# A change to a kernel

A Trainium2 kernel in raw Bass. Each change is traced through the code before it is run; then its result is given, and at the end why.

## The inputs

From the reference program:

~~~python
kernel_name = 'mk_perceiver_d4_seqx_r4_0a58b2'
~~~

The reference program's inputs, by name, type and shape:

~~~text
x: float32 [1, 128, 256]
ctx_768: float32 [1, 12544, 192]
mask_BxS2_bf1: bool [1, 12544]
L0_xattn_Wq: float32 [256, 256]
L0_xattn_Wk: float32 [192, 256]
L0_xattn_Wv: float32 [192, 256]
L0_xattn_Wo: float32 [256, 256]
L0_attn_W_qkv: float32 [768, 256]
L0_attn_b_qkv: float32 [768]
L0_attn_W_out: float32 [256, 256]
L0_attn_b_out: float32 [256]
L0_attn_W_gate: float32 [256, 256]
L0_attn_b_gate: float32 [256]
L0_attn_scale_gain: float32 [11, 16]
L0_attn_W_qscale: float32 [11, 16]
L0_attn_identity_bypass: float32 [16]
L0_ffn_gate_w: float32 [8, 256]
L0_ffn_w_gate: float32 [8, 1024, 256]
L0_ffn_w_up: float32 [8, 1024, 256]
L0_ffn_w_down: float32 [8, 256, 1024]
L1_xattn_Wq: float32 [256, 256]
L1_xattn_bq: float32 [256]
L1_xattn_Wk: float32 [192, 256]
L1_xattn_bk: float32 [256]
L1_xattn_Wv: float32 [192, 256]
L1_xattn_bv: float32 [256]
L1_xattn_Wo: float32 [256, 256]
L1_xattn_bo: float32 [256]
L1_attn_w_qkv: float32 [256, 768]
L1_attn_wo: float32 [256, 256]
L1_attn_lambda_q1: float32 [16]
L1_attn_lambda_q2: float32 [16]
L1_attn_lambda_k1: float32 [16]
L1_attn_lambda_k2: float32 [16]
L1_attn_norm_w: float32 [16, 16]
L1_ffn_router_w: float32 [8, 256]
L1_ffn_w1: float32 [8, 1024, 256]
L1_ffn_b1: float32 [8, 1024]
L1_ffn_w2: float32 [8, 256, 1024]
L1_ffn_b2: float32 [8, 256]
L2_xattn_Wq: float32 [256, 256]
L2_xattn_bq: float32 [256]
L2_xattn_Wk: float32 [192, 256]
L2_xattn_bk: float32 [256]
L2_xattn_Wv: float32 [192, 256]
L2_xattn_bv: float32 [256]
L2_xattn_Wo: float32 [256, 256]
L2_xattn_bo: float32 [256]
L2_attn_wq: float32 [256, 256]
L2_attn_wk: float32 [256, 256]
L2_attn_wv: float32 [256, 256]
L2_attn_wo: float32 [256, 256]
L2_ffn_Ws: float32 [256, 8]
L2_ffn_bs: float32 [8]
L2_ffn_W1: float32 [8, 256, 1024]
L2_ffn_b1: float32 [8, 1024]
L2_ffn_W2: float32 [8, 1024, 256]
L2_ffn_b2: float32 [8, 256]
L3_xattn_Wq: float32 [256, 1024]
L3_xattn_Wk: float32 [192, 1024]
L3_xattn_Wv: float32 [192, 1024]
L3_xattn_Wo: float32 [1024, 256]
L3_xattn_bo: float32 [256]
L3_xattn_q_down: float32 [256, 32]
L3_xattn_q_up: float32 [32, 1024]
L3_xattn_q_alpha: float32 [1]
L3_xattn_k_down: float32 [192, 32]
L3_xattn_k_up: float32 [32, 1024]
L3_xattn_k_alpha: float32 [1]
L3_xattn_v_down: float32 [192, 32]
L3_xattn_v_up: float32 [32, 1024]
L3_xattn_v_alpha: float32 [1]
L3_xattn_o_down: float32 [1024, 32]
L3_xattn_o_up: float32 [32, 256]
L3_xattn_o_alpha: float32 [1]
L3_xattn_Wk_ipa: float32 [192, 1024]
L3_xattn_Wv_ipa: float32 [192, 1024]
L3_attn_w_q: float32 [16, 64, 256]
L3_attn_w_k: float32 [16, 64, 256]
L3_attn_w_v: float32 [16, 64, 256]
L3_attn_w_o: float32 [1024, 256]
L3_ffn_Wg: float32 [256, 8]
L3_ffn_W1: float32 [8, 256, 1024]
L3_ffn_b1: float32 [8, 1024]
L3_ffn_W2: float32 [8, 1024, 256]
L3_ffn_b2: float32 [8, 256]
L3_ffn_Ws1: float32 [256, 1024]
L3_ffn_bs1: float32 [1024]
L3_ffn_Ws2: float32 [1024, 256]
L3_ffn_bs2: float32 [256]
~~~

## The kernel

This version passes the check below. Parts that the changes do not touch are left out, as marked.

~~~python
from contextlib import ExitStack
import numpy as np
import concourse.bass as bass
from concourse import mybir
F32 = mybir.dt.float32
BF16 = mybir.dt.bfloat16
F32R = mybir.dt.float32r
U8 = mybir.dt.uint8
U32 = mybir.dt.uint32
I32 = mybir.dt.int32
ALU = mybir.AluOpType
ACT = mybir.ActivationFunctionType
AX = mybir.AxisListType
T = 128
D = 256
DG = D // 128
H = 16
HD = D // H
# ... lines 19 to 22 left out
NCH = NK // CH
TPC = CH // 128
# ... lines 25 to 28 left out
SEG = 6 * HD
# ... lines 30 to 35 left out
    def sem(self, name):
        if name not in self.sems:
            self.sems[name] = self.nc.alloc_semaphore(f"{self.tag}_{name}")
        return self.sems[name]
    def sb(self, name, shape, dt=F32):
        return self.ctx.enter_context(self.nc.sbuf_tensor(f"{self.tag}_{name}", shape, dt))
# ... lines 42 to 51 left out
def at_least(eng, sem, value):
    if isinstance(value, int) and value <= 0:
        return
    eng.wait_ge(sem, value)
# ... lines 56 to 62 left out
def dram(ap, offset, pattern):
    return bass.AP(ap.tensor, offset, pattern)
def bank(g, n, lo=0, hi=BANK):
    return g.ps[:, n * BANK + lo:n * BANK + hi]
def row_view(ap, offset, n, parts=128):
    return dram(ap, offset, [[0, parts], [1, n]])
# ... lines 69 to 83 left out
        last = pe.transpose(bank(g, 7, k * 128, k * 128 + 128), g.xn[:, k * 128:k * 128 + 128], g.ident)
    last.then_inc(st.sem("xnT_in_psum"), 1)
def setup(nc, g, a):
    with ExitStack() as ctx:
        st = Stage(nc, ctx, "setup")
        block = st.block()
        @block.sync
        def _(sp):
            sp.dma_start(g.x[:], a["x"].rearrange("b t d -> (b t) d")).then_inc(st.sem("x"), 16)
            sp.wait_ge(st.sem("ones_bf"), 1)
            sp.dma_start(dram(g.ones_row, 0, [[128, NK // 128], [1, 128]]), g.ones_bf[0:NK // 128, :])\
# ... lines 95 to 105 left out
        def _(dve):
# ... lines 107 to 109 left out
            dve.tensor_copy(g.ident_bf[:], g.ident)
# ... lines 111 to 117 left out
def project_context(nc, g, a):
# ... lines 119 to 124 left out
    with ExitStack() as ctx:
        st = Stage(nc, ctx, "proj")
        sem, written = st.sem, g.drain.sem
# ... lines 128 to 147 left out
        qparts = spare[:, DG * D + 2 * D:DG * D + 2 * D + 3 * D // 2].bitcast(BF16).rearrange("p (i n) -> p i n", i=3)
# ... lines 149 to 163 left out
        def _(sp):
            def load(i):
# ... lines 166 to 169 left out
                for copy in range(2):
                    sp.dma_start(raw_b[i % 2][copy * C1:copy * C1 + C1, :], a["ctxT"][128:C, keys])\
                      .then_inc(sem(f"ctx{i % 2}"), 16)
            def load_weights(l, w, name, landed):
                cols = slice(l * D, l * D + D)
                sp.dma_start(w_a[:, w, cols], a[f"L{l}_xattn_{name}"][0:128, :]).then_inc(landed, 16)
                for copy in range(2):
                    sp.dma_start(w_b[copy * C1:copy * C1 + C1, w, cols], a[f"L{l}_xattn_{name}"][128:C, :])\
                      .then_inc(landed, 16)
            def store_parts(u):
# ... lines 180 to 182 left out
                dst = dram(g.key_parts, ((l * 3) * D + k * 128) * NK + i * W, [[NK, 128], [D * NK, 3], [1, W]])
# ... lines 184 to 188 left out
            for l in range(1, NL):
                for k in range(DG):
                    sp.dma_start(bk[:, l, k:k + 1], dram(a[f"L{l}_xattn_bk"], 128 * k, [[1, 128], [1, 1]]))\
# ... lines 192 to 196 left out
            sp.dma_start(dram(g.mask_row, 0, [[NK // 128, 128], [1, NK // 128]]), drop_bf[:])\
# ... lines 198 to 206 left out
        def _(pe):
            def key_tile(i, n):
# ... lines 209 to 211 left out
                for j, (w, x) in enumerate(((wh_a, high_a), (wh_a, low_a), (wl_a, high_a), (wh_b, both_b), (wl_b, both_b))):
# ... lines 213 to 216 left out
            def value_tile(i, t):
# ... lines 218 to 220 left out
                for j, (x, w) in enumerate(((high_a, wh_a), (high_a, wl_a), (low_a, wh_a), (both_b, wh_b), (both_b, wl_b))):
# ... lines 222 to 234 left out
            for k in range(DG):
                for j in range(DG):
                    last = pe.matmul(bank(g, 4, k * T, k * T + T), wq[:, j, k * 128:k * 128 + 128],
                                     g.xnT[:, j, :], start=(j == 0), stop=(j == DG - 1), skip_group_check=True)
# ... lines 239 to 256 left out
        def _(act):
# ... lines 258 to 263 left out
            def middle(u):
                act.wait_ge(sem("rest"), u + 1)
                act.copy(parts[u % RING][:, 1, :], rest[u % 2][:]).then_inc(sem("middle"), 1)
# ... lines 267 to 274 left out
            def round_key_weights(l):
                cols = slice(l * D, l * D + D)
                act.wait_ge(sem(f"key_weights{l}"), KEY_LOADS[l])
                act.copy(wh_a[:, 0, cols], w_a[:, 0, cols]).then_inc(sem("key_weights_rounded"), 1)
                act.copy(wh_b[:, 0, cols], w_b[:, 0, cols]).then_inc(sem("key_weights_rounded"), 1)
            def round_value_weights():
                act.wait_ge(sem("value_weights"), 16 * 3 * NL)
                act.copy(wh_a[:, 1, :], w_a[:, 1, :]).then_inc(sem("value_weights_rounded"), 1)
                act.copy(wh_b[:, 1, :], w_b[:, 1, :]).then_inc(sem("value_weights_rounded"), 1)
            def store_values(c, l):
                act.wait_ge(sem("values"), TPC * (c + 1))
                dst = dram(g.values, l * g.layer_values + c * 128 * H * TPC * VW,
# ... lines 287 to 291 left out
            for copy in range(2):
                act.dma_start(w_b[copy * C1:copy * C1 + C1, 0, 0:D], a["L0_xattn_Wk"][128:C, :])\
# ... lines 294 to 305 left out
            act.wait_ge(sem("qparts"), 1)
            act.dma_start(dram(g.query_parts, 0, [[T, 128], [D * T, 3], [128 * T, DG], [1, T]]),
                          qparts.rearrange("p i (k t) -> p i k t", k=DG)).then_inc(written("query_out"), 16)
# ... lines 309 to 321 left out
        def _(dve):
# ... lines 323 to 349 left out
            def split_query():
                link(dve.tensor_copy(qparts[:, 0, :], q))
                link(dve.tensor_tensor(qrest, q, qparts[:, 0, :], ALU.subtract))
                link(dve.tensor_copy(qparts[:, 1, :], qrest))
                dve.tensor_tensor(qparts[:, 2, :], qrest, qparts[:, 1, :], ALU.subtract).then_inc(sem("qparts"), 1)
# ... lines 355 to 406 left out
        def _(pool):
            norm_gpsimd(pool, g, st)
            for l in range(1, NL):
                cols = slice(l * D, l * D + D)
                for i, (w, high, low) in enumerate(((w_a, wh_a, wl_a), (w_b, wh_b, wl_b))):
# ... lines 412 to 417 left out
                pool.tensor_tensor(p[:, 2, :], rest[u % 2][:], p[:, 1, :], ALU.subtract).then_inc(sem("low"), 1)
PRODUCTS = (0, 1, 2, 0, 1, 0), (0, 0, 0, 1, 1, 2)
def plain_copy(pool, g, out, in_):
    return pool.tensor_tensor(out, in_, g.zeros[:, 0:in_.shape[1]], ALU.add)
def streamed_cross_attention(layer):
    masked, biased = layer == 0, layer > 0
    FLOOR = -1e20 if masked else -3.4e38
    FIRST = 1 if masked else 0
# ... lines 426 to 432 stand in the diff
    RING = DEEP * NCH
    LEAD = 9
    NU = H * NCH
    GROUP = 4
    NG = NU * TPC // GROUP
    HELD = 4 * TPC
    EDGES = [-(-c * TPC // 4) * 4 for c in range(NCH)] + [NCH * TPC]
    BURSTS = {c: (EDGES[c], EDGES[c + 1]) for c in range(NCH)}
    PAIRS, HALVES = ((0, 2), (2, 2), (4, 2), (6, 1)), ((0, 4), (4, 3))
    def groups(h):
        return HALVES if h > 1 else PAIRS
    def fills(h):
        return 1 if h < 2 else h // DEEP + (1 if h % DEEP == 2 else 0)
    def stage(nc, g, a):
        with ExitStack() as ctx:
            st = Stage(nc, ctx, name)
            sem = st.sem
            if masked:
# ... lines 451 to 456 stand in the diff
            tops = st.sb("tops", [T, 2, 2 * NCH + 1])
            maxrest = st.sb("maxrest", [T, 1])
            maxparts = [st.sb(f"maxparts{i}", [T, 32], BF16) for i in range(2)]
            max_rows = [st.sb(f"max_rows{i}", [T, 32], BF16) for i in range(2)]
            q_stack = st.sb("q_stack", [128, H, T], BF16)
            keys = st.sb("keys", [128, RING, CH], BF16)
            tiles = st.sb("tiles", [128, H, T])
# ... lines 464 to 477 left out
            def stack_rows(eng, row):
                src = dram(g.query_parts, QUERY_ROWS[row] * D * T, [[T, HD], [HD * T, H], [1, T]])
                eng.dma_start(q_stack[row:SEG:6, :, :], src).then_inc(sem("stack"), 16)
            def ones_rows(eng, slot, n, landed):
                eng.dma_start(keys[P1:P2, slot:slot + n, :], dram(g.ones_row, 0, [[0, 3], [0, n], [1, CH]]))\
                   .then_inc(landed, 16)
            def mask_rows(eng, slot, landed):
                eng.dma_start(keys[SEG:P1, slot:slot + NCH, :],
                              dram(g.mask_row, 0, [[NK, 1], [CH, NCH], [1, CH]])).then_inc(landed, 16)
# ... lines 487 to 492 left out
            def fill_values(eng, h, c, n):
                slot = h % DEEP * NCH + c
                src = dram(g.values, layer * g.layer_values + (c * 128 * H + h) * TPC * VW,
# ... lines 496 to 499 left out
            def _(sp):
                def fill_keys(h, c, n):
                    slot, landed = h % DEEP * NCH + c, sem(f"fill{h % DEEP}_{c}" if h > 1 else f"first{h}_{c}")
                    for row, part in enumerate(KEY_ROWS):
                        src = dram(g.key_parts, ((layer * 3 + part) * D + h * HD) * NK + c * CH,
                                   [[NK, HD], [1, n * CH]])
                        dst = keys[row:SEG:6, slot:slot + n, :].rearrange("p n k -> p (n k)")
                        sp.dma_start(dst, src).then_inc(landed, 16)
                if masked:
# ... lines 509 to 537 left out
            def _(pe):
                if not masked:
                    norm_tensor(pe, g, st)
                    pe.wait_ge(sem(f"ahead{layer}_wq"), 16 * 3)
                    pe.wait_ge(sem("xnT"), 1)
                    for k in range(DG):
                        for j in range(DG):
                            last = pe.matmul(bank(g, k, 0, T), g.wq[:, j, k * 128:k * 128 + 128], g.xnT[:, j, :],
# ... lines 546 to 560 stand in the diff
                        last = pe.matmul(top_slot(n)[:, s, :], q_stack[0:P1, h, :],
                                         keys[0:P1, v % RING, key:key + WIN // 2], start=True, stop=True)
                    last.then_inc(sem("top"), 1)
                def scores(k):
                    h = (k * GROUP + GROUP - 1) // (NCH * TPC)
# ... lines 566 to 571 stand in the diff
                        u, key = tile // TPC, tile % TPC * 128
                        last = pe.matmul(score_bank(k)[:, i * 128:i * 128 + 128], keys[0:P2, u % RING, key:key + 128],
                                         q_stack[0:P2, u // NCH, :], start=True, stop=True, skip_group_check=True)
                    last.then_inc(sem("scores"), 1)
                def sums(u):
                    h, c = u // NCH, u % NCH
                    first, end = BURSTS[c]
                    if u == min(BURSTS):
# ... lines 580 to 585 left out
                    for t in range(first, end):
                        row, at = 32 * (t % 4), (h * NCH * TPC + t) % HELD * 128
                        last = pe.matmul(sum_bank[row:row + VW, :], values[:, (h * NCH + t // TPC) % RING, t % TPC, :],
                                         probs[:, at:at + 128], start=(t < 4), stop=(t >= NCH * TPC - 4),
                                         skip_group_check=True)
                    last.then_inc(sem("sums"), 1)
                def gather(heads):
                    for h in heads:
                        pe.wait_ge(sem("tiles"), h + 1)
                        pe.matmul(gathered[:, h * VW:h * VW + VW], tiles[:, h, :], g.sel[:, 0:VW],
                                  start=True, stop=True, skip_group_check=True).then_inc(sem("gathered"), 1)
                for u in range(-LEAD, NU + 2):
                    v, k = u + LEAD, (u * TPC + GROUP // 2) // GROUP
                    ahead, now = v < NU, 0 <= u < NU
                    if now:
                        scores(k)
                        scores(k + 1)
                    if ahead:
                        top(v, 0)
                    if now:
                        scores(k + 2)
                    if ahead:
# ... lines 608 to 613 stand in the diff
                    if 1 <= u <= NU:
                        sums(u - 1)
# ... lines 616 to 630 stand in the diff
                        mask_rows(act, p * NCH, sem("mask_rows"))
                    act.wait_ge(sem("stack_zero"), 1)
                    act.dma_start(q_stack[SEG:P1, :, :],
                                  g.ones_bf[0:1, :].unsqueeze(1).to_broadcast([1, H, T]))\
# ... lines 635 to 644 stand in the diff
                                   [[H * TPC * VW, 128], [1, H * TPC * VW]])
                        src = g.held[:, l * H:l * H + H, :, :].rearrange("p h t e -> p (h t e)")
                        act.dma_start(dst, src).then_inc(g.drain.sem(f"values_out{l}_0"), 16)
                        values_drained(act, l, (1,))
                def exp(k):
                    act.wait_ge(sem("scores"), k + 1)
                    at_least(act, sem("sums"), -(-(k * GROUP + GROUP - HELD) // TPC))
                    act.activation(group_probs(k), score_bank(k), ACT.Exp).then_inc(sem("probs"), 1)
                def copy_tiles(h):
                    act.wait_ge(sem("sums"), NCH * (h + 1))
                    act.copy(tiles[:, h, :], sum_bank).then_inc(sem("tiles"), 1)
# ... lines 656 to 663 left out
                        copy_tiles(u // NCH - 1)
                copy_tiles(H - 1)
                if masked:
                    for l in range(1, 3):
                        values_drained(act, l, (0,))
            @block.gpsimd
            def _(pool):
                link = chain(pool, sem("pool_step"))
# ... lines 672 to 677 stand in the diff
                for i in range(2):
                    link(pool.memset(maxparts[i][:], 1.0))
                def split(h):
                    pool.wait_ge(sem("negmax"), h + 1)
                    at_least(pool, sem("turned"), h - 1)
                    m, n, parts = neg_all[:, h:h + 1], 3 * h, maxparts[h % 2][:, FIRST:FIRST + 3]
                    plain_copy(pool, g, parts[:, 0:1], m).then_inc(sem("split"), 1)
                    pool.wait_ge(sem("split"), n + 1)
# ... lines 686 to 692 left out
                def place(h):
                    pool.wait_ge(sem("turned"), h + 1)
                    for i in range(4):
                        pool.tensor_copy(q_stack[96:100, h, 32 * i:32 * i + 32], max_rows[h % 2][32 * i:32 * i + 4, :])\
# ... lines 697 to 702 left out
            def _(dve):
                link = chain(dve, sem("dve_step"))
                if not masked:
# ... lines 706 to 711 left out
                    link(dve.tensor_copy(qparts[:, 0], q[:]))
                    link(dve.tensor_tensor(qrest[:, 0], q[:], qparts[:, 0], ALU.subtract))
                    link(dve.tensor_copy(qparts[:, 1], qrest[:, 0]))
                    dve.tensor_tensor(qparts[:, 2], qrest[:, 0], qparts[:, 1], ALU.subtract).then_inc(sem("qparts"), 1)
# ... lines 716 to 741 left out
def stacked_cross_attention(layer, clamped=False):
    masked, biased = layer == 0, layer > 0
    FLOOR = -CLAMP if clamped else -1e20 if masked else -3.4e38
    P1 = SEG + 4 if masked else SEG
    P2 = SEG + 4 if masked else SEG + 3
    name = f"L{layer}_xattn"
    LOADS = 5 if masked else 4
    STACK = 16 * (7 if masked else 6)
    AHEAD = 2
    def stage(nc, g, a):
        with ExitStack() as ctx:
# ... lines 753 to 757 left out
            qparts = st.sb("qparts", [128, 3, DG, T], BF16)
# ... lines 759 to 777 left out
            if masked:
# ... lines 779 to 789 left out
            def _(sp):
                def fill(c, h):
                    for part, at, copies in ((0, 0, 3), (1, 3, 2), (2, 5, 1)):
                        src = dram(g.key_parts, ((layer * 3 + part) * D + h * HD) * NK + c * CH,
                                   [[NK, HD], [0, copies], [1, CH]])
                        sp.dma_start(keys[at * HD:(at + copies) * HD, h, :], src).then_inc(sem(f"head{h}"), 16)
                    if masked:
                        sp.dma_start(keys[SEG + 3:SEG + 4, h, :], dram(g.mask_row, c * CH, [[CH, 1], [1, CH]]))\
                          .then_inc(sem(f"head{h}"), 16)
                    src = dram(g.values, layer * g.layer_values + (c * (128 * H) + h) * (TPC * VW),
# ... lines 800 to 803 left out
                if biased:
                    for k in range(DG):
                        sp.dma_start(bq[:, k:k + 1], dram(a[f"{name}_bq"], 128 * k, [[1, 128], [1, 1]]))\
                          .then_inc(sem("wq"), 16)
                if masked:
                    sp.dma_start(mask8[:], a["mask"].rearrange("(p n) -> p n", p=128)).then_inc(sem("mask"), 16)
                    sp.wait_ge(sem("drop"), 1)
                    sp.dma_start(dram(g.mask_row, 0, [[NK // 128, 128], [1, NK // 128]]), drop_bf[:])\
                      .then_inc(sem("mask"), 16)
                    sp.wait_ge(sem("mask"), 32)
                sp.dma_start(keys[SEG:SEG + 3, :, :].rearrange("p h (n t) -> p (h n) t", t=128),
# ... lines 815 to 818 left out
                sp.wait_ge(sem("qparts"), 1)
                for part in range(3):
                    sp.dma_start(dram(g.query_parts, part * D * T, [[T, 128], [128 * T, DG], [1, T]]),
                                 qparts[:, part, :, :]).then_inc(sem("qparts_out"), 16)
                sp.wait_ge(sem("qparts_out"), 48)
                for at, copies in ((0, 3), (3, 2), (5, 1)):
                    for part in range(copies):
                        src = dram(g.query_parts, part * D * T, [[T, HD], [HD * T, H], [1, T]])
                        sp.dma_start(q_top[at * HD + part:(at + copies) * HD:copies, :, :], src)\
                          .then_inc(sem("stack"), 16)
                if masked:
                    sp.wait_ge(sem("top_zero"), 1)
                    sp.dma_start(q_top[SEG + 3:SEG + 4, :, :],
                                 g.ones_bf[0:1, :].unsqueeze(1).to_broadcast([1, H, T]))\
                      .then_inc(sem("stack"), 16)
# ... lines 834 to 842 left out
            def _(pe):
# ... lines 844 to 851 left out
                if masked:
# ... lines 853 to 855 left out
                pe.wait_ge(sem("stack"), STACK)
# ... lines 857 to 864 left out
                def turn_max(u, h):
# ... lines 866 to 869 left out
                    pe.transpose(small_bf, maxparts[h % 2][:], g.ident_bf[:]).then_inc(sem("max_turned"), 1)
# ... lines 871 to 874 left out
                def scores(u, h, gr):
# ... lines 876 to 878 left out
                    for t in range(GT):
                        key = (gr * GT + t) * 128
                        last = pe.matmul(score_banks(gr)[:, t * 128:t * 128 + 128],
                                         keys[0:P2, h, key:key + 128], q_shift[0:P2, h, :],
                                         start=True, stop=True, skip_group_check=True)
                    last.then_inc(sem("scores"), 1)
                def sums(u, h, gr):
# ... lines 886 to 888 left out
                    for t in range(GT):
                        tile = gr * GT + t
                        row = 32 * (tile % 4)
                        last = pe.matmul(bank(g, 6, 0, T)[row:row + VW, :], values[:, h, tile, :],
                                         probs[gr][:, t * 128:t * 128 + 128],
                                         start=(tile < 4), stop=(tile >= TPC - 4), skip_group_check=True)
# ... lines 895 to 936 left out
            def _(act):
# ... lines 938 to 941 left out
                def copy_tiles(u):
                    act.wait_ge(sem("sums"), 2 * (u + 1))
                    at_least(act, sem("gathered"), u)
                    act.copy(tiles[:], bank(g, 6, 0, T)).then_inc(sem("tiles"), 1)
# ... lines 946 to 948 left out
                def chunk(c, first=False, last=False):
                    for h in range(H):
                        u = c * H + h
                        if clamped and not (last and h == H - 1):
                            act.wait_ge(sem("max_turned"), u + 2)
                            at_least(act, sem("low_in_psum"), u + 1)
                            act.copy(max_rows[:], small_bf).then_inc(sem("max_rows"), 1)
# ... lines 956 to 962 left out
                if clamped:
                    act.wait_ge(sem("max_turned"), 1)
                    act.copy(max_rows[:], small_bf).then_inc(sem("max_rows"), 1)
# ... lines 966 to 972 left out
            def _(pool):
# ... lines 974 to 976 left out
                if masked:
                    pool.memset(q_top[96:128, :, :], 0.0).then_inc(sem("top_zero"), 1)
                if masked:
# ... lines 980 to 1031 left out
            def _(dve):
# ... lines 1033 to 1039 left out
                if masked:
# ... lines 1041 to 1051 left out
                if masked:
                    link(dve.tensor_scalar(q[:], q[:], any_key[:], None, ALU.mult))
                dve.tensor_copy(qparts[:, 0], q[:]).then_inc(sem("q"), 1)
                dve.wait_ge(sem("q"), 1)
                link(dve.tensor_tensor(qrest[:, 0], q[:], qparts[:, 0], ALU.subtract))
                link(dve.tensor_copy(qparts[:, 1], qrest[:, 0]))
                dve.tensor_tensor(qparts[:, 2], qrest[:, 0], qparts[:, 1], ALU.subtract).then_inc(sem("qparts"), 1)
# ... lines 1059 to 1117 left out
                dve.wait_ge(sem("stack"), STACK)
                link(dve.tensor_copy(q_shift[0:SEG, :, :], q_top[0:SEG, :, :]))
# ... lines 1120 to 1131 left out
def query_weights(eng, g, a, layer):
    landed = g.ahead[layer].sem("wq")
    eng.dma_start(g.wq[:], a[f"L{layer}_xattn_Wq"].rearrange("(k p) n -> p k n", p=128)).then_inc(landed, 16)
    for k in range(DG):
        eng.dma_start(g.bq[:, k:k + 1], dram(a[f"L{layer}_xattn_bq"], 128 * k, [[1, 128], [1, 1]])).then_inc(landed, 16)
# ... lines 1137 to 1212 left out
def clip_guard(nc, g):
    SMALLEST = 104.0
    with ExitStack() as ctx:
        st = Stage(nc, ctx, "clip_guard")
        sem = st.sem
        fits, low_enough = st.sb("fits", [T, H]), st.sb("low_enough", [T, H])
        row = st.sb("row", [T, 1])
        block = st.block()
        @block.vector
        def _(dve):
# ... lines 1223 to 1226 left out
            dve.tensor_reduce(row[:], fits[:], AX.X, ALU.min).then_inc(sem("row"), 1)
# ... lines 1228 to 1230 left out
        def _(pe):
            pe.wait_ge(sem("row"), 1)
            pe.matmul(bank(g, 0, 0, 1), g.ones[:], row[:], start=True, stop=True).then_inc(sem("fitting"), 1)
# ... lines 1234 to 1245 left out
TW = 2 * C + 2
def wide_buffers(nc, g, ctx):
    def sb(name, shape, dt=F32):
        return ctx.enter_context(nc.sbuf_tensor(f"wide_{name}", shape, dt))
# ... lines 1250 to 1257 left out
def load_chunk(sp, g, a, c, sem):
    keys = slice(c * CH, c * CH + CH)
    sp.dma_start(g.ctx_a[:], a["ctxT"][0:128, keys]).then_inc(sem, 16)
    for copy in range(2):
        sp.dma_start(g.ctx_b[copy * C1:copy * C1 + C1, :], a["ctxT"][128:C, keys]).then_inc(sem, 16)
    src = dram(a["ctx"], c * CH * C, [[C, 128], [128 * C, TPC], [1, C]])
# ... lines 1264 to 1280 left out
def absorbed_queries(nc, g, a):
    n = "L3_xattn_"
    with ExitStack() as ctx:
        st = Stage(nc, ctx, "L3_q")
        sem = st.sem
# ... lines 1286 to 1301 left out
        def _(sp):
# ... lines 1303 to 1306 left out
            for i, which in enumerate("qkv"):
# ... lines 1308 to 1315 left out
        def _(pe):
# ... lines 1317 to 1346 left out
            for i in range(IG):
                cols = slice(i * 128, i * 128 + 128)
                out = bank(g, 0, 256 + i * IPA, 256 + i * IPA + IPA)
                pe.matmul(out, wk_ipa_a[:, cols], ipa_a[:], start=True, stop=False, skip_group_check=True)
                last = pe.matmul(out, wk_ipa_b[:, cols], ipa_b[:], start=False, stop=True, skip_group_check=True)
# ... lines 1352 to 1362 left out
            for h in range(H):
                rows, i = slice(64 * (h % 2), 64 * (h % 2) + 64), h // 2
                last = pe.matmul(bank(g, 3 + h % 2, i * IPA, i * IPA + IPA), qT[rows, i, :], k_ipa[rows, i, :],
                                 start=True, stop=True, skip_group_check=True)
            last.then_inc(sem("ipa_scores"), 1)
            pe.wait_ge(sem("wk"), IG)
            for h in range(H):
# ... lines 1370 to 1373 left out
                pe.matmul(out[:, 0:T], wkT[rows, i, 0:128], qT[rows, i, :], start=True, stop=True,
                          skip_group_check=True)
                for copy in range(2):
                    last = pe.matmul(out[copy * C1:copy * C1 + C1, T:2 * T], wkT[rows, i, 128:C], qT[rows, i, :],
                                     start=True, stop=True, skip_group_check=True)
# ... lines 1379 to 1420 left out
        def _(dve):
# ... lines 1422 to 1454 left out
            for odd in range(2):
                s = bank(g, 3 + odd, 0, IG * IPA).rearrange("p (i j) -> p i j", j=IPA)
                mine = slice(odd, H, 2)
                link(dve.tensor_reduce(top[:, mine], s, AX.X, ALU.max))
                ins = dve.tensor_tensor(p[:, mine, :], s, top[:, mine].unsqueeze(2).to_broadcast([T, IG, IPA]),
# ... lines 1460 to 1478 left out
def absorbed_cross_attention(nc, g, a):
    with ExitStack() as ctx:
        st = Stage(nc, ctx, "L3_units")
        sem = st.sem
# ... lines 1483 to 1499 left out
        def _(pe):
# ... lines 1501 to 1520 left out
            def sums(u, gr):
# ... lines 1522 to 1525 left out
                for t in range(GT):
                    tile, cols = gr * GT + t, slice(t * 128, t * 128 + 128)
                    rhs = g.tokens[:, u // H % 2, tile, :]
                    pe.matmul(out, high[gr][:, cols], rhs, start=(tile == 0), stop=False, skip_group_check=True)
                    last = pe.matmul(out[:, 0:C + 2], low[gr][:, cols], rhs[:, 0:C + 2], start=False,
                                     stop=(tile == TPC - 1), skip_group_check=True)
# ... lines 1532 to 1543 left out
        def _(act):
# ... lines 1545 to 1554 left out
            def keep_high(u, gr):
                act.wait_ge(sem("turned"), 2 * u + gr + 1)
                at_least(act, sem("sums"), 2 * (u - 1) + gr + 1)
                act.copy(high[gr][:], turned_banks(gr)).then_inc(sem("high"), 1)
# ... lines 1559 to 1578 left out
        def _(dve):
# ... lines 1580 to 1603 left out
            def take(u):
                h, part = u % H, bank(g, 6 + u % 2, 0, TW)
                dve.wait_ge(sem("sums"), 2 * (u + 1))
                dve.wait_ge(sem("factor"), u + 1)
                dve.scalar_tensor_tensor(out=acc[:, h, :], in0=acc[:, h, :], scalar=factor[:, u % 4:u % 4 + 1],
                                         in1=part[:, 0:CW], op0=ALU.mult, op1=ALU.add).then_inc(sem("scaled"), 1)
                dve.wait_ge(sem("scaled"), u + 1)
                dve.tensor_tensor(acc[:, h, 0:C], acc[:, h, 0:C], part[:, C + 2:TW], ALU.add)\
# ... lines 1612 to 1633 left out
def finish_absorbed(nc, g, a):
    n = "L3_xattn_"
    with ExitStack() as ctx:
        st = Stage(nc, ctx, "L3_out")
        sem = st.sem
# ... lines 1639 to 1652 left out
        def _(pe):
            pe.wait_ge(sem("o"), 1)
            for h in range(H + 1):
# ... lines 1656 to 1661 left out
                if h > 0:
# ... lines 1663 to 1666 left out
                    pe.matmul(b, oT_a[j % 2][:], g.wv_a[:, cols], start=True, stop=False, skip_group_check=True)
                    last = pe.matmul(b, oT_b[j % 2][:], g.wv_b[:, cols], start=False, stop=True,
                                     skip_group_check=True)
# ... lines 1670 to 1686 left out
        def _(act):
            for h in range(H):
# ... lines 1689 to 1692 left out
                act.copy(oT_a[h % 2][:], b[:, 0:T])
                act.copy(oT_b[h % 2][:], b[0:C1, T:2 * T]).then_inc(sem("oT"), 1)
            act.wait_ge(sem("outT_in_psum"), 1)
            for j in range(2):
                last = act.copy(outT[:, 4 * j:4 * j + 4, :].rearrange("p i t -> p (i t)"), bank(g, 5 + j))
# ... lines 1698 to 1723 left out
class Maps:
    def __init__(self, st, n, width, lhsT, rhs, value, mask=None):
        self.st, self.n, self.nb, self.width = st, n, n // 4, width
# ... lines 1727 to 1733 left out
    def tensor(self, pe, g):
        sem, nb = self.st.sem, self.nb
        for step in range(nb + 3):
            if step < nb:
                if step >= 4:
                    pe.wait_ge(sem("map_shifted"), step - 3)
                for m in range(4 * step, 4 * step + 4):
                    last = pe.matmul(bank(g, step % 4, m % 4 * T, m % 4 * T + T), self.lhsT(m), self.rhs(m),
                                     start=True, stop=True, skip_group_check=True)
# ... lines 1743 to 1751 left out
            if step >= 3:
                b = step - 3
                pe.wait_ge(sem("map_turned"), b + 1)
                for m in range(4 * b, 4 * b + 4):
                    last = pe.matmul(self.out(g, m), self.pT[:, b % 2, m % 4, :], self.value(m), start=True,
                                     stop=True, skip_group_check=True)
                last.then_inc(sem("map_out"), 1)
    def vector(self, dve, g):
        sem = self.st.sem
# ... lines 1761 to 1781 left out
    def scalar(self, act, g):
        sem, nb = self.st.sem, self.nb
        for step in range(nb + 2):
# ... lines 1785 to 1788 left out
            if step >= 2:
# ... lines 1790 to 1793 left out
                act.copy(self.pT[:, b % 2, :, :].rearrange("p m t -> p (m t)"), bank(g, 4 + b % 2))\
# ... lines 1795 to 1802 left out
    sem = st.sem
    pe.wait_ge(sem("attn"), 1)
    for k in range(DG):
        last = pe.transpose(bank(g, base, k * 128, k * 128 + 128), src[:, k * 128:k * 128 + 128], g.ident)
# ... lines 1807 to 1809 left out
        last = pe.matmul(bank(g, base + 1, 0, D), srcT[:, k, :], w[:, k, :], start=(k == 0), stop=(k == DG - 1))
    last.then_inc(sem("y"), 1)
def add_projected(dve, g, st, srcT, base):
    sem = st.sem
# ... lines 1814 to 1817 left out
def differential_attention(nc, g, a):
    HALF = HD // 2
    n = "L1_attn_"
    with ExitStack() as ctx:
        st = Stage(nc, ctx, "L1_attn")
        sem = st.sem
# ... lines 1824 to 1838 left out
        def _(sp):
            sp.dma_start(w[:], a[n + "w_qkv"].rearrange("(k p) n -> p k n", p=128)).then_inc(sem("w"), 16)
            for i, which in enumerate(("q1", "k1", "q2", "k2")):
# ... lines 1842 to 1846 left out
        def _(pe):
# ... lines 1848 to 1850 left out
            for i in range(2 * DG):
                for k in range(DG):
                    last = pe.matmul(bank(g, 0, i * T, i * T + T), w[:, k, i * 128:i * 128 + 128], g.xnT[:, k, :],
                                     start=(k == 0), stop=(k == DG - 1), skip_group_check=True)
# ... lines 1855 to 1921 left out
def rotary_attention(nc, g, a):
    n = "L2_attn_"
    with ExitStack() as ctx:
        st = Stage(nc, ctx, "L2_attn")
        sem = st.sem
# ... lines 1927 to 1938 left out
        def _(sp):
            for i, which in enumerate("qkv"):
# ... lines 1941 to 1979 left out
        def _(dve):
# ... lines 1981 to 1991 left out
            for i, (f0, f1, op) in enumerate(((cos, sin, ALU.subtract), (sin, cos, ALU.add))):
# ... lines 1993 to 2010 left out
def causal_attention(nc, g, a):
    n = "L3_attn_"
    with ExitStack() as ctx:
        st = Stage(nc, ctx, "L3_attn")
        sem = st.sem
# ... lines 2016 to 2031 left out
        def _(pe):
            norm_tensor(pe, g, st)
            pe.wait_ge(sem("xnT"), 1)
            for j, (w, which) in enumerate(((wq, "q"), (wk, "k"))):
                pe.wait_ge(sem(f"w{which}"), 16)
                for i in range(IG):
                    for k in range(DG):
                        last = pe.matmul(bank(g, 2 * j + i // 4, i % 4 * T, i % 4 * T + T),
                                         w[:, k, i * 128:i * 128 + 128], g.xnT[:, k, :],
                                         start=(k == 0), stop=(k == DG - 1), skip_group_check=True)
# ... lines 2042 to 2062 left out
        def _(act):
            act.wait_ge(sem("qk_in_psum"), 2)
            for j in range(2):
                act.copy(kT[:, 4 * j:4 * j + 4, :].rearrange("p i t -> p (i t)"), bank(g, 2 + j))\
                   .then_inc(sem("k"), 1)
            act.wait_ge(sem("v_in_psum"), 1)
            for j in range(2):
                act.copy(v[:, j * BANK:j * BANK + BANK], bank(g, 4 + j)).then_inc(sem("v"), 1)
# ... lines 2071 to 2105 left out
def wavelet_mixing(nc, g, a):
# ... lines 2107 to 2114 left out
    with ExitStack() as ctx:
        st = Stage(nc, ctx, "L0_attn")
        sem = st.sem
# ... lines 2118 to 2124 left out
        weight, part = st.sb("weight", [T, NO, H]), st.sb("part", [T, N2, H])
# ... lines 2126 to 2146 left out
        def _(pe):
# ... lines 2148 to 2162 left out
            for k in range(DG):
                last = pe.matmul(bank(g, 4, k * NB, k * NB + NB), qT[:, k, :], wscale[:].rearrange("p i s -> p (i s)"),
                                 start=True, stop=True, skip_group_check=True)
            last.then_inc(sem("scales_in_psum"), 1)
            pe.wait_ge(sem("qkv"), 2)
            for i, o in enumerate(OFFSETS[1:]):
# ... lines 2169 to 2195 left out
        def _(dve):
# ... lines 2197 to 2235 left out
            link(dve.tensor_scalar(part[:], by_scale[:, 0:N2, :], D4[2], None, ALU.mult))
            dve.tensor_tensor(weight[:, 2:2 + N2, :], weight[:, 2:2 + N2, :], part[:], ALU.add)
# ... lines 2238 to 2268 left out
def expert_ffn(layer, router, w1, w2, w_up=None, router_bias=None, b1=None, b2=None, shared=None, picks=None,
# ... lines 2270 to 2273 left out
    LEAD = 1 if w_up else 2
    def stage(nc, g, a):
        with ExitStack() as ctx:
# ... lines 2277 to 2310 left out
            def _(sp):
                def load(e, par, name1, name2, nameup=None, at=None):
                    at = e if at is None else at
                    at_least(sp, sem("inner_in_psum"), 2 * e - 2)
                    for buf, name in ((w1_buf, name1), (up_buf, nameup)):
                        if name:
                            src = dram(a[n + name], at * (D * FF), [[FF, 128], [128 * FF, DG], [1, FF]])
                            sp.dma_start(buf[par][:], src).then_inc(sem(f"w1_{par}"), 16)
                    at_least(sp, sem("back"), 2 * e - 2)
                    src = dram(a[n + name2], at * (D * FF), [[D, 128], [128 * D, FG], [1, D]])
# ... lines 2321 to 2341 left out
            def _(pe):
# ... lines 2343 to 2349 left out
                def inner_products(i, w):
# ... lines 2351 to 2355 left out
                    for slot, buf in enumerate((w1_buf, up_buf)[:2 if w_up else 1]):
                        for j in range(UG):
                            col = (half * UG + j) * 128
                            for k in range(DG):
                                last = pe.matmul(bank(g, 2 * slot + half, j * T, j * T + T),
                                                 buf[par][:, k, col:col + 128], g.xnT[:, k, :],
                                                 start=(k == 0), stop=(k == DG - 1), skip_group_check=True)
# ... lines 2363 to 2379 left out
                for w in range(LEAD):
# ... lines 2381 to 2395 left out
                def pair(i):
                    for w in range(4):
                        if not (isinstance(i, int) and 4 * i + w + LEAD >= NU):
                            inner_products(i, w + LEAD)
# ... lines 2400 to 2438 left out
            def _(dve):
# ... lines 2440 to 2469 left out
                else:
# ... lines 2471 to 2473 left out
                    mine = probs[:].unsqueeze(2).to_broadcast(wide)
                    other = probs[:].unsqueeze(1).to_broadcast(wide)
                    link(dve.tensor_tensor(over[:], other, mine, ALU.is_gt))
                    link(dve.tensor_tensor(same[:], other, mine, ALU.is_equal))
# ... lines 2478 to 2537 left out
def gathered_experts(layer, attention, ahead, router, w1, w2, picks, w_up=None, router_bias=None, b1=None, b2=None,
# ... lines 2539 to 2541 left out
    G = 128 // SL
# ... lines 2543 to 2548 left out
    def stage(nc, g, a):
        with ExitStack() as outer:
# ... lines 2551 to 2559 left out
            def load_weights(sp, name, e):
                if name == w2:
                    src = dram(a[n + name], e * (D * FF), [[D, 128], [128 * D, FG], [1, D]])
                    sp.dma_start(w2_of(e).rearrange("p (j d) -> p j d", j=FG), src).then_inc(wst.sem(f"w2_{e}"), 16)
                else:
                    buf = w1_buf if name == w1 else up_buf
                    src = dram(a[n + name], e * (D * FF), [[FF, 128], [128 * FF, DG], [1, FF]])
# ... lines 2567 to 2581 left out
    def experts(nc, g, wst, router_w, bias, b1_rows, b2_rows, w1_buf, up_buf, w2_of, load_weights):
        with ExitStack() as ctx:
# ... lines 2584 to 2612 left out
            def _(pe):
# ... lines 2614 to 2631 left out
                for k in range(DG):
                    last = pe.matmul(bank(g, 5, k * E * SL, (k + 1) * E * SL), g.xn[:, k * 128:k * 128 + 128],
                                     slots[:].rearrange("t e s -> t (e s)"), start=True, stop=True, skip_group_check=True)
# ... lines 2635 to 2637 left out
                def inner_products(group, half):
                    mine = range(group * G, group * G + G)
                    for e in mine:
# ... lines 2641 to 2644 left out
                    if b1:
                        pe.wait_ge(sem("owner"), 1)
                        pe.matmul(gate_bank(group, half), owner[:, group * G:group * G + G, :].rearrange("o e s -> o (e s)"),
                                  b1_rows[:, half * HALF:half * HALF + HALF], start=True, stop=False,
                                  skip_group_check=True)
                        first = False
                    for out, buf in ((gate_bank(group, half), w1_buf), (up_bank(half), up_buf))[:2 if w_up else 1]:
                        for k in range(DG):
                            for e in mine:
                                rows = slice(e % G * SL, e % G * SL + SL)
                                col = k * FF + half * HALF
                                last = pe.matmul(out[rows, :], xgT[:, k, e * SL:e * SL + SL],
                                                 buf[:, e, col:col + HALF], start=(first and k == 0),
                                                 stop=(k == DG - 1), skip_group_check=True)
# ... lines 2659 to 2667 left out
                def back(group):
                    mine = range(group * G, group * G + G)
                    for e in mine:
                        pe.wait_ge(landed(f"w2_{e}"), 16)
                    pe.wait_ge(sem("actT"), 2 * group + 2)
                    for j in range(FG):
                        for e in mine:
                            rows = slice(e % G * SL, e % G * SL + SL)
                            last = pe.matmul(bank(g, 4 + group, 0, D)[rows, :], actT[:, group, j, rows],
                                             w2_of(e)[:, j * D:j * D + D], start=(j == 0), stop=(j == FG - 1),
                                             skip_group_check=True)
# ... lines 2679 to 2704 left out
            def _(act):
                act.wait_ge(sem("logits_shifted"), 1)
                act.activation(probs[:], probs[:], ACT.Exp).then_inc(sem("logits_exp"), 1)
                def part(buf, group, half):
                    return buf[:, group, half * HALF:half * HALF + HALF]
                def square(group, half):
                    act.wait_ge(sem("inner_in_psum"), 2 * group + half + 1)
                    act.activation(part(cube, group, half), gate_bank(group, half), ACT.Square)\
                       .then_inc(sem("square"), 1)
                def bend(group, half):
                    if w_up:
                        act.wait_ge(sem("inner_in_psum"), 2 * group + half + 1)
                        act.activation(part(tanh, group, half), gate_bank(group, half), ACT.Tanh, scale=0.5)\
                           .then_inc(sem("tanh"), 1)
                    else:
                        act.wait_ge(sem("cube"), 2 * group + half + 1)
                        act.activation(part(tanh, group, half), part(cube, group, half), ACT.Tanh,
                                       scale=GELU_SCALE * GELU_CUBE).then_inc(sem("tanh"), 1)
                def keep(group, half):
                    act.wait_ge(sem("turned"), 2 * group + half + 1)
                    act.copy(actT[:, group, half * FG // 2:(half + 1) * FG // 2, :].rearrange("p j s -> p (j s)"), bank(g, 7))\
# ... lines 2726 to 2750 left out
            def _(dve):
# ... lines 2752 to 2795 left out
                def part(buf, group, half):
                    return buf[:, group, half * HALF:half * HALF + HALF]
                def third_power(group, half):
                    dve.wait_ge(sem("square"), 2 * group + half + 1)
                    dve.scalar_tensor_tensor(out=part(cube, group, half), in0=part(cube, group, half),
                                             scalar=1.0 / GELU_CUBE, in1=gate_bank(group, half), op0=ALU.add,
                                             op1=ALU.mult).then_inc(sem("cube"), 1)
                def unit(group, half):
                    u = 2 * group + half
                    dve.wait_ge(sem("tanh"), u + 1)
                    first = part(tanh, group, half) if w_up else part(act_out, group, half)
                    last = dve.scalar_tensor_tensor(out=first, in0=part(tanh, group, half), scalar=1.0,
                                                    in1=gate_bank(group, half), op0=ALU.add, op1=ALU.mult)
                    if w_up:
                        last.then_inc(sem("gated"), 1)
                        dve.wait_ge(sem("gated"), u + 1)
                        last = dve.tensor_tensor(part(act_out, group, half), first, up_bank(half), ALU.mult)
# ... lines 2813 to 2837 left out
def build(nc, a, out, stages=None):
    with ExitStack() as ctx:
        g = Shared()
        def sb(name, shape, dt=F32):
            return ctx.enter_context(nc.sbuf_tensor(name, shape, dt))
        g.ps = ctx.enter_context(nc.psum_tensor("psum", [128, 8 * BANK], F32))
# ... lines 2844 to 2848 left out
        g.ident_bf = sb("ident_bf", [128, 128], BF16)
# ... lines 2850 to 2859 left out
        g.query_parts = nc.dram_tensor("query_parts", (3, D, T), BF16, kind="Internal").ap()
# ... lines 2861 to 2873 left out
        st = Stage(nc, ctx, "store")
# ... lines 2875 to 2893 left out
def layout(inputs):
# ... lines 2895 to 2908 left out
    host["rope"] = np.stack([np.cos(angle), np.sin(angle)]).astype(np.float32)
# ... lines 2910 to 2925 left out
~~~

## The check

Each version is built for the chip and then run in the instruction-level simulator with its race detector on. The run must end, and the outputs must be finite and agree with the reference within bounds. A version can fail by a data race, a semaphore race, a deadlock, NaN or inf, wrong values, a read of memory that it has not written, or a refusal by the build. The simulator fills memory that was never written with NaN and refuses most reads of bytes that still belong to an earlier tile.

## Change 1, to the kernel above

~~~diff
--- before.py
+++ after.py
@@ -426,7 +426,8 @@
     P1 = SEG + FIRST
     P2 = P1 + 3
     name = f"L{layer}_xattn"
-    STACK = 16 * (7 if masked else 6)
+    STACK = 16 * 7
+    FOUR = 4
     KEY_ROWS, QUERY_ROWS = (0, 0, 0, 1, 1, 2), (0, 1, 2, 0, 1, 0)
     WIN = CH // 2
     DEEP = 3
@@ -451,6 +452,7 @@
                 st.adopt(g.drain)
             if not masked:
                 st.adopt(g.ahead[layer])
+                pick = st.sb("pick", [128, 3, 128 // HD, HD, 6], BF16)
                 q = st.sb("q", [128, DG, T])
                 qrest = st.sb("qrest", [128, 2, DG, T])
                 qparts = st.sb("qparts", [128, 3, DG, T], BF16)
@@ -546,15 +548,31 @@
                                              start=(j == 0), stop=(j == DG - 1))
                     last.then_inc(sem("q_in_psum"), 1)
                     pe.wait_ge(sem("q"), DG)
-                pe.wait_ge(sem("stack"), STACK)
+                def stack_four(four):
+                    at_least(pe, sem("stack"), four - 2)
+                    for i in range(FOUR):
+                        h = four * FOUR + i
+                        for part in range(3):
+                            last = pe.matmul(bank(g, 4 + four % 3, i * T, i * T + T)[0:SEG, :],
+                                             pick[:, part, h % 8, :, :].rearrange("p d r -> p (d r)"),
+                                             qparts[:, part, h // 8, :], start=(part == 0), stop=(part == 2),
+                                             skip_group_check=True)
+                    last.then_inc(sem("stack_in_psum"), 1)
                 if masked:
+                    pe.wait_ge(sem("stack"), STACK)
                     pe.wait_ge(sem("mask_rows"), 32)
+                else:
+                    pe.wait_ge(sem("qparts"), 1)
+                    pe.wait_ge(sem("pick"), 6)
+                    stack_four(0)
                 def top(v, w):
                     h, c, n = v // NCH, v % NCH, 2 * v + w
                     if masked and w == 0 and v == 2 * NCH:
                         pe.wait_ge(sem("late_rows"), 32)
                     if w == 0 and c in dict(groups(h)):
                         pe.wait_ge(sem(f"fill{h % DEEP}_{c}" if h > 1 else f"first{h}_{c}"), 96 * fills(h))
+                    if not masked and w == 0 and v % (FOUR * NCH) == 0:
+                        pe.wait_ge(sem("stack"), h // FOUR + 1)
                     at_least(pe, sem("maxed"), n - 1)
                     for s in range(2):
                         key = w * WIN + s * (WIN // 2)
@@ -566,6 +584,8 @@
                     pe.wait_ge(sem("shifted"), 4 * (h + 1))
                     if k == 0:
                         pe.wait_ge(sem("key_rows"), 16)
+                        if not masked:
+                            pe.wait_ge(sem("stack"), FOUR)
                     at_least(pe, sem("probs"), k - 2)
                     for i in range(GROUP):
                         tile = k * GROUP + i
@@ -608,6 +628,8 @@
                         top(v, 1)
                     if now and u % 2 == 0:
                         scores(k + 3)
+                    if not masked and 1 <= u + LEAD < FOUR:
+                        stack_four(u + LEAD)
                     if u == NU - 2:
                         pe.wait_ge(sem("maxed"), 2 * NU)
                         gather(range(H - 2))
@@ -616,15 +638,16 @@
                 gather(range(H - 2, H))
             @block.scalar
             def _(act):
+                def keep_stack(four):
+                    act.wait_ge(sem("stack_in_psum"), four + 1)
+                    act.copy(q_stack[0:SEG, four * FOUR:four * FOUR + FOUR, :].rearrange("p h t -> p (h t)"),
+                             bank(g, 4 + four % 3)[0:SEG, :]).then_inc(sem("stack"), 1)
                 if masked:
                     act.wait_ge(g.drain.sem("query_out"), 16)
+                    for row in range(6):
+                        stack_rows(act, row)
                 else:
-                    act.wait_ge(sem("qparts"), 1)
-                    act.dma_start(dram(g.query_parts, 0, [[T, 128], [D * T, 3], [128 * T, DG], [1, T]]), qparts[:])\
-                       .then_inc(sem("qparts_out"), 16)
-                    act.wait_ge(sem("qparts_out"), 16)
-                for row in range(6):
-                    stack_rows(act, row)
+                    keep_stack(0)
                 if masked:
                     act.wait_ge(g.drain.sem("mask_out"), 16)
                     for p in range(2):
@@ -635,10 +658,10 @@
                        .then_inc(sem("stack"), 16)
                     parts_drained(act)
                     values_drained(act, 0, range(2))
-                else:
-                    act.wait_ge(sem("stack"), STACK)
                 for c, n in HALVES:
                     fill_values(act, 0, c, n)
+                for four in range(1, 1 if masked else FOUR):
+                    keep_stack(four)
                 if masked:
                     for l in range(1, 3):
                         dst = dram(g.values, l * g.layer_values + (NCH - 1) * 128 * H * TPC * VW,
@@ -672,6 +695,11 @@
                 if not masked:
                     norm_gpsimd(pool, g, st)
                     pool.wait_ge(sem("rstd"), 1)
+                    pool.memset(pick[:], 0.0).then_inc(sem("pick_zero"), 1)
+                    pool.wait_ge(sem("pick_zero"), 1)
+                    mine = g.ident_bf[:].rearrange("p (h d) -> p h d", d=HD)
+                    for row, part in enumerate(QUERY_ROWS):
+                        pool.tensor_copy(pick[:, part, :, :, row], mine).then_inc(sem("pick"), 1)
                 if masked:
                     pool.memset(q_stack[96:128, :, :], 0.0).then_inc(sem("stack_zero"), 1)
                     pool.wait_ge(sem("stack_zero"), 1)
~~~

### Trace

1. The hunks in order.
   - Constants: `STACK = 16 * 7`, new `FOUR = 4`.
   - Allocation: `pick`, [128, 3, 8, 16, 6] BF16, unmasked stages only.
   - Tensor queue: `stack_four` writes PSUM banks `4 + four % 3` and increments `stack_in_psum`. The wait on `stack` becomes masked-only; the unmasked branch waits for `qparts` and `pick`.
   - `top` and `scores`: new waits on `stack`. The main loop calls `stack_four(1..3)`.
   - Scalar queue: `keep_stack` copies PSUM to `q_stack[0:96]`. The DRAM round trip through `query_parts` becomes masked-only.
   - GpSimd: `pick` is zeroed and filled, with `pick_zero` and `pick`.

2. Geometry. `SEG = 6 * HD`, D = 256 and H = 16 give HD = 16 and SEG = 96. The loop runs three groups per unit plus one on even units, so TPC = 14. `LEAD` is 9 and `HALVES` covers 7 chunks, so NCH = 7, CH = 1792 and WIN/2 = 448. For unmasked stages FIRST = 0, P1 = 96 and P2 = 99.

3. Does `STACK` agree with its users? The masked stage had 16 * 7, which is six `stack_rows` plus the ones row, and keeps it. The unmasked PE and scalar waits on `STACK` are both removed in the diff. No other printed line in this stage waits on `STACK`.

4. What does `pick` hold? Shape `[128, 3, 128 // HD, HD, 6]` is 2304 bf16 elements, or 4608 bytes per partition. Its GpSimd lines are `pool.memset(pick[:], 0.0)`, a wait for `pick_zero`, then six copies of `ident_bf` viewed [128, 8, 16] into `pick[:, part, :, :, row]`. Both sides are [128, 8, 16] in SBUF, which GpSimd may access. The memset is waited for before the first copy, which is the wait the Trainium skill's GPSIMD page asks for in cross-core cases. The six copies write different `row` elements, two bytes each at a step of 12, so none overwrites another. `ident_bf` is written in `setup`.

5. Are the values right? For h = 5, part 1, `pick[:, 1, 5]` viewed as `(d r)` is [128, 96], contiguous. Rows with QUERY_ROWS = 1 are r = 1 and r = 4. Column 6d + 1 picks input row 80 + d. So out[6d + 1, t] = qparts[80 + d, 1, h // 8, t]. The old DMA put head dimension d at `q_stack[row:SEG:6]`, which is the same partition 6d + row. Head 9 takes h // 8 = 1 and h % 8 = 1, global row 128 + 16 + d = 144 + d, which is right. Each output has one non-zero product among the three parts, so the fp32 sum is an exact bf16 value and the copy to bf16 loses nothing.

6. Do the accumulation flags disturb neighbouring heads? Within one bank the four heads sit at columns 0, 128, 256 and 384. Each runs start, middle, stop before the next begins. The Trainium skill's PSUM page says a first matmul clears bits over the whole bank in the written quadrants, but leaves data. Finished heads are not accumulated again, so their data stands.

7. Who orders `qparts` and `pick` before the PE? `pe.wait_ge(sem("qparts"), 1)` follows the last DVE subtract. The DVE operations before it go through `link`, and the earlier DMA reader depended on the same increment. `pe.wait_ge(sem("pick"), 6)` needs all six copies, and no smaller value is waited for.

8. Bank reuse. `stack_four(0)`, (1), (2) take banks 4, 5, 6; (3) takes bank 4 again. Its `at_least(pe, sem("stack"), 1)` waits until `keep_stack(0)` has read bank 4. `keep_stack(four)` waits for `stack_in_psum >= four + 1`, attached to the last matmul of the four. Could scores collide with copies from banks 4 to 6? `scores(0)` waits for `stack >= 4`, so all four copies are over before any score is written. The probability wait `k - 2` shows three rotating score banks; top slots need two pairs of 448-column banks, four in all. The definitions of `top_slot`, `score_bank` and `sum_bank` are left out. The query projection uses banks 0 and 1, apart from 4 to 6.

9. Readiness of `q_stack`. `top(0, 0)` has v % 28 = 0 and waits `stack >= 1`. v = 28 is head 4 and waits for 2; v = 56 waits for 3; v = 84 waits for 4. Within each window only heads of that four are read, over 0:96. `scores` reads 0:99; rows 96 to 98 come from `place`, whose copies precede `shifted` as before. `place` touches partitions 96:100 and the scalar copy 0:96, so they are disjoint.

10. Can the queues block each other? PE: `stack_four(0)`, then u = -9 gives v = 0, top(0), which waits for `keep_stack(0)`; the scalar queue runs that first. At v = 1, 2, 3 `stack_four(1..3)` are issued after the tops; the tops depend on key fills and DVE's `maxed`. Scalar: `keep_stack(0)`, the value DMAs, then `keep_stack(1..3)`, each needing only those PE steps. The first `exp` comes after, and the first score at u = 0, v = 9, long after `stack_four(3)`. No cycle appears. The body of `fill_values` is partly left out, but it stood before the exps already.

11. Semaphore ordering. In unmasked stages every `stack` increment is by one from the scalar queue, strictly FIFO by the PSUM page. Thresholds 1 to 4 each name one copy. The DMA increments on `stack` belong to masked stages only.

12. Operand legality. `act.copy` reads fp32 PSUM at partition 0, 96 partitions by 512 columns, and writes bf16 SBUF; four heads of `q_stack` are contiguous, so `p h t -> p (h t)` merges. The matmul has bf16 operands, K = 128, M = 96, N = 128 within one bank. The removed wait on `qparts_out` went with the DMA it guarded; nothing printed unmasked reads `query_parts` afterwards.

13. Space. The 4608 added bytes have no complete total to join, since several allocations are left out.

14. Weighing. No printed line leaves an access unordered. The riskiest new access is the reuse of banks 4 to 6 by scores, closed by `pe.wait_ge(sem("stack"), FOUR)`. What remains is unprinted bank definitions and the SBUF total. The forecast is a pass.

Verdict before the run: it passes the check (chance of passing: 80 in 100).

### Result

The version passed the check. It also gave the right result on a Trainium2 chip.

## Why change 1 passed

A near version failed with a data race:

~~~text
PsumBankConflict: PSUM bank conflict (core 0): PE WRITE(psum) and the earlier Activation READ(psum) both use PSUM bank 4, partitions 0-31, and nothing orders them: the earlier instruction is Activation instruction #668 and engine PE is only synchronized with Activation instructions through #663.
Prior Instruction I-17110 : ACT TensorCopy wait:S[L1_xattn_stack_in_psum]>=4 out=[dt.bfloat16@L1_xattn_q_stack_set+1536:[[2048, 96], [1, 512]]] in=[dt.float32@psum_set+2048:[[4096, 96], [1, 512]]]  update:S[L1_xattn_stack]++1
[cut]
~~~

From that version to this one:

~~~diff
--- before.py
+++ after.py
@@ -585,4 +585,6 @@
                     if k == 0:
                         pe.wait_ge(sem("key_rows"), 16)
+                        if not masked:
+                            pe.wait_ge(sem("stack"), FOUR)
                     at_least(pe, sem("probs"), k - 2)
                     for i in range(GROUP):
~~~

The easiest place to break is PSUM banks 4 to 6. `stack_four` fills `bank(g, 4 + four % 3, ...)`, so fours 0 and 3 both use bank 4, and the scores, whose bank definition is left out, seem to take these banks next. On the tensor queue `stack_four(3)` is issued at `u + LEAD` = 3, and the first `scores` at 9. Issue order there does not show that the scalar engine has finished reading.

Before that first score the printed waits on `stack` reach only 1: `top` at v = 0, and `at_least(pe, sem("stack"), four - 2)` at four = 3. `at_least(pe, sem("probs"), k - 2)` does nothing for k = 0, 1 and 2. So only `pe.wait_ge(sem("stack"), FOUR)` under `k == 0` makes the PE wait for `keep_stack(3)` before that first score.

The near version lacks exactly that wait. Its message shows an Activation copy that waits for `L1_xattn_stack_in_psum` >= 4 and writes `q_stack` at +1536, which is 12 * 128, so four = 3. It reads PSUM at 2048, bank 4. The conflicting PE write is not named; it is likely `scores(0)`. The rule, two engines on one PSUM bank and the same partitions need an order, is in the message and in the PSUM page of the Trainium skill. The near version on a chip is not run.

The trace in hindsight. Step 8 decided it: it named the score reuse of bank 4 and the wait for `stack` >= 4 that closes it. One statement is too wide. Step 12 says "nothing printed unmasked reads `query_parts` afterwards", but `stacked_cross_attention` reads `g.query_parts` outside its `if masked`. It does so after its own writes and its wait for 48, so no fault follows.

Step 8's three score banks and four top banks were inferred, since those definitions are left out; the message supports bank 4 being shared. Step 9's link from `place` to `shifted` and step 10's place of the first `exp` also rest on left-out lines. The pass settles the space doubt of step 13, and finds no conflict from the unprinted bank definitions on this run.

To carry over. When a change stages data in PSUM banks that a later phase writes, check that the first writer of that phase waits for the last copy out of those banks, not merely for the copy that its own operands need.
